# A change to a kernel

A Trainium2 kernel in raw Bass. Each change is traced through the code before it is run; then its result is given, and at the end why.

## The inputs

The reference program's inputs, by name, type and shape:

~~~text
x: float32 [4, 256, 128]
ctx_1024: float32 [4, 512, 128]
mask_Bx1xSxS2_ik1: int32 [4, 1, 256, 512]
L0_xattn_W_out: float32 [128, 128]
L0_xattn_b_out: float32 [128]
L0_ffn_gate_w: float32 [8, 128]
L0_ffn_gate_bias: float32 [8]
L0_ffn_w1: float32 [8, 256, 128]
L0_ffn_w2: float32 [8, 128, 256]
L0_ffn_w3: float32 [8, 256, 128]
L0_ffn_sw1: float32 [256, 128]
L0_ffn_sw2: float32 [128, 256]
L0_ffn_sw3: float32 [256, 128]
~~~

## The kernel

This version passes the check below. Parts that the changes do not touch are left out, as marked.

~~~python
from contextlib import ExitStack
import numpy as np
import concourse.bass as bass
from concourse import mybir
F32 = mybir.dt.float32
BF16 = mybir.dt.bfloat16
I32 = mybir.dt.int32
U32 = mybir.dt.uint32
F32R = mybir.dt.float32r
ALU = mybir.AluOpType
ACT = mybir.ActivationFunctionType
AX = mybir.AxisListType
P = 128
B, SQ, D, SK = 4, 256, 128, 512
HEADS, DH = 16, 8
GH = 4
GROUPS = HEADS // GH
STEPS = B * GROUPS
KT = SK // P
QT = SQ // P
TOK = B * SQ
TT = TOK // P
E, INTER, TOPK = 8, 256, 2
MT = INTER // P
HALF = 512
NHALF = TOK // HALF
HT = HALF // P
EPS = 1e-5
MASKED = -99957650920014020608.0
SCALE = 1.0 / float(np.sqrt(DH))
LOWEST = -3.0e38
MINUS_ONES = 0xBF80BF80
K_PARTS = [0, 0, 0, 1, 1, 2]
Q_PARTS = [0, 1, 2, 0, 1, 0]
SLOTS = len(K_PARTS)
SHIFT_ROW = 64
SUM_ROW = DH
C_ID, C_LT = 0, P
C_W = P + E * E
W_SLOTS = 5
UNITS = ([(e, 0) for e in range(W_SLOTS)] + [(e, 1) for e in range(1, W_SLOTS)]
         + [(e, h) for e in range(W_SLOTS, E + 1) for h in range(NHALF)] + [(0, 1)])
LAST = len(UNITS) - 1
CUT = LAST - 1
LAG = 2
def routed(v):
    return sum(e > 0 for e, _ in UNITS[:v])
def split_behind(v):
    e = W_SLOTS + (v - W_SLOTS - LAG) // 2
    return e if v >= W_SLOTS + LAG and (v - W_SLOTS - LAG) % 2 == 0 and e <= E else None
def gated(v, m=MT - 1):
    return v + 1 if v < CUT else CUT + MT * (v - CUT) + m + 1
def slot(e):
    return 1 + (e - 1) % (W_SLOTS - 1) if e else 0
def last_unit(e):
    return max(v for v, (f, _) in enumerate(UNITS) if f == e)
def half_units(h):
    return [v for v, (_, g) in enumerate(UNITS) if g == h]
def build(nc, xT, ctxT, ctx, mask, wo, bo, gateT, gbias, ffn, cst, outT, comb):
    with ExitStack() as st:
        def sb(name, shape, dt=F32):
            return st.enter_context(nc.sbuf_tensor(name, shape, dt))
        def sem(name):
            return st.enter_context(nc.semaphore(name))
        def sems(name, n=2):
            return [sem(f"{name}{i}") for i in range(n)]
        cs = sb("cs", [P, C_W])
        ident = cs[:, C_ID:C_ID + P]
        mean_w = sb("mean_w", [P, P])[:]
        ones = sb("ones", [P, P])[:]
        lower = cs[:, C_LT:C_LT + E * E]
# ... lines 72 to 75 left out
        mask_i = sb("mask_i", [P, 2 * QT, SK], I32)
        mask_b = sb("mask_b", [P, B * QT, SK], BF16)
        wo_sb = sb("wo_sb", [P, D])
        bo_sb = sb("bo_sb", [P, 1])
# ... lines 80 to 82 left out
        q_part = sb("q_part", [P, 3, SQ], BF16)
        k_rest = sb("k_rest", [P, SK])
        q_rest = sb("q_rest", [P, SQ])
        k_st = [sb(f"k_st{i}", [P, HEADS, SK], BF16) for i in range(2)]
        q_st = [sb(f"q_st{i}", [P, HEADS, SQ], BF16) for i in range(2)]
        v_st = sb("v_st", [P, GROUPS, KT, GH, 32])
        junk = sb("junk", [P, QT, SK], BF16)
# ... lines 90 to 98 left out
        dif = [sb(f"dif{i}", [P, SQ]) for i in range(2)]
# ... lines 100 to 104 left out
        qn = sb("qn", [P, SQ])
        x1 = sb("x1", [P, TOK])
# ... lines 107 to 117 left out
        cwT = sb("cwT", [E * HT, P])
        w_raw = [sb(f"w_raw{i}", [P, 3 * INTER]) for i in range(2)]
        w_p = [[sb(f"w_p{i}_{r}", [P, 3 * INTER], F32R)[:] for r in range(2)] for i in range(W_SLOTS - 2)]
        words = k_st[0][:].rearrange("p h k -> p (h k)").bitcast(F32R)
        w_p += [[words[:, 3 * INTER * (2 * i + r):3 * INTER * (2 * i + r + 1)] for r in range(2)] for i in range(2)]
        g_p = [[sb(f"g_p{i}_{r}", [P, MT, HALF], F32R) for r in range(2)] for i in range(2)]
        def reuse(i):
            return prob[0][:, i].rearrange("p j q -> p (j q)")
        sil = [reuse(0), reuse(1)]
        gat = [reuse(2), reuse(3)]
        cb = [prob[1][:, i, 0:HALF // SQ].rearrange("p j q -> p (j q)") for i in range(3)]
        ps = st.enter_context(nc.psum_tensor("ps", [P, 8, 512], F32))
        MAXB, PVB, MISC = 4, 6, 7
        H3 = [2, 4]
        def H1(v):
            return 0 if v else MAXB
        YB = 6
        cst_in, x0_in, x_in, k0_in, k_in, v_in, m0_in, m_in, wo_in, gate_in = [
            sem(n) for n in "cst_in x0_in x_in k0_in k_in v_in m0_in m_in wo_in gate_in".split()]
        k_stacked, q_stacked, shift_in = sems("k_stacked"), sems("q_stacked"), sems("shift_in")
        stack_zero, ones_ok = sems("stack_zero"), sems("ones_ok")
        consts_ok = sem("consts_ok")
        identb_ok, v_placed, v_zero, mask_ok = sem("identb_ok"), sem("v_placed"), sem("v_zero"), sem("mask_ok")
        kp_chain, kp_ok, qp_chain, qp_ok = sem("kp_chain"), sem("kp_ok"), sem("qp_chain"), sem("qp_ok")
        max_scored, max_taken = sem("max_scored"), sem("max_taken")
        sp_chain, sp_ok, srow_ok = sem("sp_chain"), sem("sp_ok"), sem("srow_ok")
        scored, exp_ok = sem("scored"), sem("exp_ok")
        pv_ok, pv_copied, pvt_ok, rsum_ok, on_ok = sem("pv_ok"), sem("pv_copied"), sem("pvt_ok"), sem("rsum_ok"), sem("on_ok")
        misc_written, oT_ok, x1_ok = sem("misc_written"), sem("oT_ok"), sem("x1_ok")
        dif_ok, sq_ok, var_ok = sems("dif_ok"), sems("sq_ok"), sems("var_ok")
        rstd_ok, diag_ok, norm_ok = sems("rstd_ok"), sems("diag_ok"), sems("norm_ok")
        xh_ok, xl_ok = sem("xh_ok"), sem("xl_ok")
        lg_ok, r_chain, ex_in, ex_ok, cw_ok, cwT_ok = (
# ... lines 151 to 156 left out
        gat_ok, gh_ok, gl0_ok, gl_ok, y_ok, ot_ok, out_done = (
            sem("gat_ok"), sem("gh_ok"), sem("gl0_ok"), sem("gl_ok"), sem("y_ok"), sem("ot_ok"), sem("out_done"))
        def low_ready(v, m=MT - 1):
            return (gl_ok, gated(v, m) - 1) if v else (gl0_ok, 1)
        def misc_ops(n, u, place):
# ... lines 162 to 180 left out
        VALUES_AT = {0: (0, 1), 1: (2, 3)}
        TURN_AT = 3
        SPLIT_AT = [(4, 1), (5, 0), (9, 0), (13, 0), (14, 1)]
# ... lines 184 to 188 left out
        misc_at = {op: i for i, op in enumerate(misc_all)}
        block = st.enter_context(nc.Block())
        @block.sync
        def _(sp):
            sp.dma_start(xt[:, 0:SQ], xT[:, 0:SQ]).then_inc(x0_in, 16)
            sp.dma_start(cs[:], cst).then_inc(cst_in, 16)
            sp.dma_start(mask_i[:, 0:QT, :], mask[0:SQ].rearrange("(t p) k -> p t k", p=P)).then_inc(m0_in, 16)
            def stack(b):
                i = b % 2
                if b >= 2:
                    sp.wait_ge(scored, KT * GROUPS * (b - 1))
                else:
                    sp.wait_ge(stack_zero[i], 2)
                for parts, st, part_of, stacked, chain, done in (
                        (K_PARTS, k_st[i], k_part, k_stacked[i], kp_chain, kp_ok),
                        (Q_PARTS, q_st[i], q_part, q_stacked[i], qp_chain, qp_ok)):
                    for part, ready in enumerate([(chain, 3 * b + 1), (chain, 3 * b + 3), (done, b + 1)]):
                        sp.wait_ge(*ready)
                        for s in range(SLOTS):
                            if parts[s] == part:
                                sp.dma_start(st[DH * s:DH * s + DH, :, :], part_of[:, part, :]).then_inc(stacked, 16)
            stack(0)
            sp.dma_start(xt[:, SQ:], xT[:, SQ:]).then_inc(x_in, 16)
            sp.dma_start(mask_i[:, QT:, :], mask[SQ:2 * SQ].rearrange("(t p) k -> p t k", p=P)).then_inc(m_in, 16)
            for e in range(2):
                sp.dma_start(w_raw[e][:], ffn[e]).then_inc(w_in[e], 16)
            for b in range(1, B):
                stack(b)
                if b + 1 < B:
                    sp.wait_ge(mask_ok, b)
                    i = (b + 1) % 2
                    sp.dma_start(mask_i[:, QT * i:QT * (i + 1), :],
                                 mask[SQ * (b + 1):SQ * (b + 2)].rearrange("(t p) k -> p t k", p=P)
                                 ).then_inc((m0_in, m_in)[i], 16)
            def load_w(e):
                sp.wait_ge(wl_ok, e - 1)
                sp.dma_start(w_raw[e % 2][:], ffn[e]).then_inc(w_in[e % 2], 16)
            def load_cb(v):
                e, h = UNITS[v]
                k = routed(v)
                if k >= 3:
                    sp.wait_ge(scaled_ok, k - 2)
                sp.dma_start(cb[k % 3], comb[e - 1:e, HALF * h:HALF * (h + 1)].broadcast_to([P, HALF])
                             ).then_inc(cb_in[k % 3], 16)
            def store_comb(h):
                sp.wait_ge(cwT_ok, h + 1)
                sp.dma_start(comb[:, HALF * h:HALF * (h + 1)].rearrange("e (t p) -> e t p", p=P), cwT[:]
                             ).then_inc(comb_out, 16)
                sp.wait_ge(comb_out, 16 * (h + 1))
            for e in range(2, W_SLOTS):
                load_w(e)
            store_comb(0)
            load_w(W_SLOTS)
            sp.wait_ge(pv_ok, STEPS)
            for v in range(1, W_SLOTS):
                load_cb(v)
            store_comb(1)
            for v in range(W_SLOTS, LAST):
                load_cb(v)
                if split_behind(v) and split_behind(v) < E:
                    load_w(split_behind(v) + 1)
            for h in range(NHALF):
                sp.wait_ge(ot_ok, h + 1)
                sp.dma_start(outT[:, h * HALF:(h + 1) * HALF], x1[:, h * HALF:(h + 1) * HALF]).then_inc(out_done, 16)
            sp.wait_ge(out_done, 16 * NHALF)
        @block.scalar
        def _(act):
            act.dma_start(kT[:, 0, :], ctxT[0]).then_inc(k0_in, 16)
            def square(i, b):
                act.wait_ge(dif_ok[i], b + 1)
                nc.scalar.activation(sq[i][:], dif[i][:], ACT.Square).then_inc(sq_ok[i], 1)
            square(0, 0)
            for first in (x0_in, cst_in, k0_in, m0_in):
                act.wait_ge(first, 16)
            act.dma_start(vN[:], ctx.rearrange("(t p) d -> p t d", p=P)).then_inc(v_in, 16)
            act.dma_start(kT[:, 1:, :], ctxT[1:].rearrange("b d k -> d b k")).then_inc(k_in, 16)
            act.dma_start(wo_sb[:], wo).then_inc(wo_in, 16)
# ... lines 266 to 268 left out
            def shift_row(n):
                b, g = divmod(n, GROUPS)
                act.wait_ge(misc_written, misc_at["shift", n] + 1)
                if n >= 2:
                    act.wait_ge(shift_in[n % 2], 16 * (n // 2))
                nc.scalar.copy(s_row[:, n % 2, :], ps[0:3 * GH, MISC, 0:SQ // 2].bitcast(BF16)).then_inc(srow_ok, 1)
                act.wait_ge(srow_ok, n + 1)
                if g == 0 and b >= 2:
                    act.wait_ge(scored, KT * GROUPS * (b - 1))
                if n == 0:
# ... lines 279 to 283 left out
            def pv_copy(n):
                act.wait_ge(pv_ok, n + 1)
                if n:
                    act.wait_ge(pvt_ok, n)
                nc.scalar.copy(pv_sb[:], ps[:, PVB, 0:SQ]).then_inc(pv_copied, 1)
            def oT_copy(b):
                act.wait_ge(misc_written, misc_at["oT", b] + 1)
                nc.scalar.copy(oT[:], ps[:, MISC, 0:SQ]).then_inc(oT_ok, 1)
            def cwT_copy(h):
                act.wait_ge(misc_written, misc_at["cwT", h] + 1)
                if h:
                    act.wait_ge(comb_out, 16 * h)
                nc.scalar.copy(cwT[:], ps[0:E * HT, MISC, 0:P]).then_inc(cwT_ok, 1)
            def route_exp(h):
                act.wait_ge(ex_in, h + 1)
                nc.scalar.activation(ex[:], ex[:], ACT.Exp).then_inc(ex_ok, 1)
            def x_high(b):
                act.wait_ge(norm_ok[1], b + 1)
                c = slice(SQ * b, SQ * (b + 1))
                nc.scalar.copy(xn2_p[0][:, c], xn2[:, c]).then_inc(xh_ok, 1)
            def w_high(e):
                act.wait_ge(w_in[e % 2], 16 * (e // 2 + 1))
                if e == 3:
                    act.wait_ge(scored, KT * GROUPS * (B - 1))
                if e >= W_SLOTS:
                    act.wait_ge(y_ok, last_unit(e - W_SLOTS + 1) + 1)
                nc.scalar.copy(w_p[slot(e)][0], w_raw[e % 2][:]).then_inc(wh_ok, 1)
            def misc_use(what, i):
                if what == "shift":
                    shift_row(i)
                if what == "mean1":
                    square(0, i)
                if what == "mean2":
                    square(1, i)
                if what == "oT":
                    oT_copy(i)
                if what == "cwT":
                    cwT_copy(i)
# ... lines 322 to 342 left out
            def silu(v):
                act.wait_ge(h1_ok, v + 1)
                if v >= 2:
                    act.wait_ge(gat_ok, v - 1)
                nc.scalar.activation(sil[v % 2], ps[:, H1(v):H1(v) + MT, :].rearrange("p m t -> p (m t)"),
                                     ACT.Silu).then_inc(sil_ok, 1)
            def gate_high(v):
                act.wait_ge(gat_ok, v + 1)
                if v >= 2:
                    act.wait_ge(y_ok, v - 1)
                nc.scalar.copy(g_p[v % 2][0][:].rearrange("p m t -> p (m t)"), gat[v % 2]).then_inc(gh_ok, 1)
            pv_copy(STEPS - 1)
            silu(0)
# ... lines 356 to 367 left out
            cwT_copy(1)
            for v in range(5, LAST):
                silu(v)
                gate_high(v - 1)
                if split_behind(v):
                    w_high(split_behind(v))
            def gate_high_tile(v, m):
                act.wait_ge(gat_ok, gated(v, m))
                if m == 0:
                    act.wait_ge(y_ok, v - 1)
                nc.scalar.copy(g_p[v % 2][0][:, m, :], gat[v % 2][:, HALF * m:HALF * (m + 1)]).then_inc(gh_ok, 1)
            for m in range(MT):
                gate_high_tile(CUT, m)
            for m in range(MT):
                act.wait_ge(h1_ok, LAST + m + 1)
                nc.scalar.activation(sil[LAST % 2][:, HALF * m:HALF * (m + 1)], ps[:, m, :], ACT.Silu).then_inc(sil_ok, 1)
            for m in range(MT):
                gate_high_tile(LAST, m)
        @block.gpsimd
        def _(pool):
            G = nc.gpsimd
            G.memset(mhalf[:], -0.5).then_inc(v_zero, 1)
            G.memset(k_st[0][:].bitcast(U32), 0).then_inc(stack_zero[0], 1)
            pool.wait_ge(stack_zero[0], 2)
            G.memset(k_st[0][SHIFT_ROW:SHIFT_ROW + 3, :, :].bitcast(U32), MINUS_ONES).then_inc(ones_ok[0], 1)
            pool.wait_ge(ones_ok[0], 1)
            pool.wait_ge(v_zero, 1)
            def power(i, b):
                pool.wait_ge(var_ok[i], b + 1)
                G.tensor_tensor(rstd[i][:], vareps[i][:], mhalf[:], ALU.pow).then_inc(rstd_ok[i], 1)
            def split_q(b):
                pool.wait_ge(norm_ok[0], b + 1)
                pool.wait_ge(q_stacked[(b - 1) % 2], 16 * SLOTS * ((b - 1) // 2 + 1))
                G.tensor_copy(q_part[:, 0, :], qn[:]).then_inc(qp_chain, 1)
                pool.wait_ge(qp_chain, 3 * b + 1)
                G.tensor_tensor(q_rest[:], qn[:], q_part[:, 0, :], ALU.subtract).then_inc(qp_chain, 1)
                pool.wait_ge(qp_chain, 3 * b + 2)
                G.tensor_copy(q_part[:, 1, :], q_rest[:]).then_inc(qp_chain, 1)
                pool.wait_ge(qp_chain, 3 * b + 3)
                G.tensor_tensor(q_part[:, 2, :], q_rest[:], q_part[:, 1, :], ALU.subtract).then_inc(qp_ok, 1)
            def split_k(b):
                pool.wait_ge(k_stacked[(b - 1) % 2], 16 * SLOTS * ((b - 1) // 2 + 1))
                G.tensor_copy(k_part[:, 0, :], kT[:, b, :]).then_inc(kp_chain, 1)
                pool.wait_ge(kp_chain, 3 * b + 1)
                G.tensor_tensor(k_rest[:], kT[:, b, :], k_part[:, 0, :], ALU.subtract).then_inc(kp_chain, 1)
                pool.wait_ge(kp_chain, 3 * b + 2)
                G.tensor_copy(k_part[:, 1, :], k_rest[:]).then_inc(kp_chain, 1)
                pool.wait_ge(kp_chain, 3 * b + 3)
                G.tensor_tensor(k_part[:, 2, :], k_rest[:], k_part[:, 1, :], ALU.subtract).then_inc(kp_ok, 1)
            def shift_parts(n):
                i = n % 2
                pool.wait_ge(max_taken, QT * GH * (n + 1))
                if n >= 2:
                    pool.wait_ge(srow_ok, n - 1)
# ... lines 422 to 429 left out
            def place_v(n):
                b, g = divmod(n, GROUPS)
                if n >= GROUPS:
                    pool.wait_ge(pv_ok, n - GROUPS + 1)
                G.tensor_copy(
                    v_st[:, g, :, :, 0:DH],
                    vN[:, KT * b:KT * b + KT, GH * DH * g:GH * DH * (g + 1)].rearrange("p t (j d) -> p t j d", d=DH)
                ).then_inc(v_placed, 1)
            def split_x(b):
                pool.wait_ge(norm_ok[1], b + 1)
                c = slice(SQ * b, SQ * (b + 1))
                G.tensor_copy(xn2_p[0][:, c], xn2[:, c]).then_inc(xh_ok, 1)
                pool.wait_ge(xh_ok, b + 1)
                G.tensor_tensor(xn2_p[1][:, c], xn2[:, c], xn2_p[0][:, c].bitcast(F32), ALU.subtract).then_inc(xl_ok, 1)
            def w_low(e):
                pool.wait_ge(wh_ok, e + 1)
                i = slot(e)
                G.tensor_tensor(w_p[i][1], w_raw[e % 2][:], w_p[i][0].bitcast(F32), ALU.subtract).then_inc(wl_ok, 1)
            power(0, 0)
            G.memset(v_st[:], 0.0).then_inc(v_zero, 1)
            pool.wait_ge(v_zero, 2)
            G.memset(v_st[:, :, :, :, SUM_ROW:SUM_ROW + 1], 1.0).then_inc(v_zero, 1)
            G.memset(k_st[1][:].bitcast(U32), 0).then_inc(stack_zero[1], 1)
            pool.wait_ge(stack_zero[1], 2)
            G.memset(k_st[1][SHIFT_ROW:SHIFT_ROW + 3, :, :].bitcast(U32), MINUS_ONES).then_inc(ones_ok[1], 1)
            pool.wait_ge(ones_ok[1], 1)
            pool.wait_ge(v_zero, 3)
            shift_parts(0)
            power(0, 1)
            shift_parts(1)
            pool.wait_ge(v_in, 16)
            place_v(0)
# ... lines 462 to 464 left out
            for n in range(STEPS):
                b, g = divmod(n, GROUPS)
                for u in range(KT):
                    for what, i in misc_ops(n, u, "a"):
# ... lines 469 to 485 left out
            def scale(v):
                k = routed(v)
                pool.wait_ge(cb_in[k % 3], 16 * (k // 3 + 1))
                pool.wait_ge(sil_ok, v + 1)
                s = sil[v % 2].rearrange("p (m t) -> p m t", m=MT)
                G.tensor_tensor(s, s, cb[k % 3].unsqueeze(1).broadcast_to([P, MT, HALF]), ALU.mult
                                ).then_inc(scaled_ok, 1)
# ... lines 493 to 495 left out
            G.tensor_tensor(g_p[0][1][:].rearrange("p m t -> p (m t)"), gat[0],
                            g_p[0][0][:].bitcast(F32).rearrange("p m t -> p (m t)"), ALU.subtract).then_inc(gl0_ok, 1)
            scale(2)
            scale(3)
# ... lines 500 to 505 left out
        def _(dve):
            V = nc.vector
            def norm_dif(i, b):
                src = (xt, x1)[i]
                dve.wait_ge(misc_written, misc_at[f"mean{i + 1}", b] + 1)
                if i == 1:
                    dve.wait_ge(x1_ok, b + 1)
                V.tensor_tensor(dif[i][:], src[:, SQ * b:SQ * (b + 1)], ps[:, MISC, 0:SQ],
                                ALU.subtract).then_inc(dif_ok[i], 1)
            def norm_var(i, b):
                dve.wait_ge(misc_written, misc_at[f"var{i + 1}", b] + 1)
                V.tensor_scalar(vareps[i][:], ps[:, MISC, 0:QT], EPS, None, ALU.add).then_inc(var_ok[i], 1)
            def norm_diag(i, b):
                dve.wait_ge(rstd_ok[i], b + 1)
                for t in range(QT):
                    ins = V.tensor_scalar(diag[i][:, t, :], ident, rstd[i][:, t:t + 1], None, ALU.mult)
                ins.then_inc(diag_ok[i], 1)
            def norm_out(i, b):
                dve.wait_ge(misc_written, misc_at[f"bc{i + 1}", b] + 1)
                if i == 0 and b:
                    dve.wait_ge(qp_ok, b)
                out = (qn[:], xn2[:, SQ * b:SQ * (b + 1)])[i]
                V.tensor_tensor(out, dif[i][:], ps[:, MISC, 0:SQ], ALU.mult).then_inc(norm_ok[i], 1)
            def masks(b):
                dve.wait_ge((m0_in, m_in)[b % 2], 16 * (b // 2 + 1))
                i = b % 2
                V.tensor_scalar(mask_b[:, QT * b:QT * (b + 1), :], mask_i[:, QT * i:QT * (i + 1), :], 0.0, MASKED,
                                ALU.is_equal, ALU.mult).then_inc(mask_ok, 1)
            def row_max(n, j, tiles=range(QT)):
                b = n // GROUPS
                if n >= 2 and j == 0 and tiles[0] == 0:
                    dve.wait_ge(sp_ok, n - 1)
                for t in tiles:
                    dve.wait_ge(max_scored, QT * (GH * n + j) + t + 1)
                    V.tensor_tensor_reduce(out=junk[:, t, :], in0=ps[:, MAXB + t, :], in1=mask_b[:, QT * b + t, :],
                                           scale=1.0, scalar=LOWEST, op0=ALU.add, op1=ALU.max,
                                           accum_out=rmax[:, n % 2, t, j:j + 1]).then_inc(max_taken, 1)
            def normalize(n):
                b, g = divmod(n, GROUPS)
                dve.wait_ge(pvt_ok, n + 1)
                o = ps[:, PVB, SQ:2 * SQ].rearrange("p (t j d) -> p t j d", t=QT, j=GH)
                V.reciprocal(rsum[:], o[:, :, :, SUM_ROW]).then_inc(rsum_ok, 1)
                dve.wait_ge(rsum_ok, n + 1)
                if g == 0 and b:
                    dve.wait_ge(misc_written, misc_at["oT", b - 1] + 1)
                V.tensor_tensor(o_nat[:, :, GH * g:GH * (g + 1), :], o[:, :, :, 0:DH],
                                rsum[:].unsqueeze(3).broadcast_to([P, QT, GH, DH]), ALU.mult).then_inc(on_ok, 1)
            def residual(b):
                dve.wait_ge(misc_written, misc_at["wout", b] + 1)
                if b == 0:
                    dve.wait_ge(wo_in, 32)
                V.scalar_tensor_tensor(out=x1[:, SQ * b:SQ * (b + 1)], in0=ps[:, MISC, 0:SQ], scalar=bo_sb[:, 0:1],
                                       in1=xt[:, SQ * b:SQ * (b + 1)], op0=ALU.add, op1=ALU.add).then_inc(x1_ok, 1)
            def gate_copy(b):
                dve.wait_ge(misc_written, misc_at["gate", b] + 1)
                V.tensor_copy(lg[:, QT * b:QT * (b + 1), :],
                              ps[:, MISC, 0:QT * E].rearrange("p (t e) -> p t e", e=E)).then_inc(lg_ok, 1)
            def misc_use(what, i):
                if what in ("mean1", "mean2"):
                    norm_dif(int(what[-1]) - 1, i)
                if what in ("var1", "var2"):
                    norm_var(int(what[-1]) - 1, i)
                if what in ("bc1", "bc2"):
                    norm_out(int(what[-1]) - 1, i)
                if what == "wout":
                    residual(i)
                if what == "gate":
                    gate_copy(i)
            def split(part, rest, src, chain, done, before=0):
                V.tensor_copy(part[:, 0, :], src).then_inc(chain, 1)
                dve.wait_ge(chain, before + 1)
                V.tensor_tensor(rest[:], src, part[:, 0, :], ALU.subtract).then_inc(chain, 1)
                dve.wait_ge(chain, before + 2)
                V.tensor_copy(part[:, 1, :], rest[:]).then_inc(chain, 1)
                dve.wait_ge(chain, before + 3)
                V.tensor_tensor(part[:, 2, :], rest[:], part[:, 1, :], ALU.subtract).then_inc(done, 1)
            steps = [0]
            def link(ins):
                steps[0] += 1
                ins.then_inc(r_chain, 1)
                dve.wait_ge(r_chain, steps[0])
            def route_scores(h):
                dve.wait_ge(lg_ok, 2 * (h + 1))
                l = lg[:, HT * h:HT * (h + 1), :]
                link(V.tensor_reduce(r1[:], l, AX.X, ALU.max))
                V.tensor_tensor(ex[:], l, r1[:].unsqueeze(2).broadcast_to([P, HT, E]), ALU.subtract).then_inc(ex_in, 1)
            def route_weights(h):
                dve.wait_ge(ex_ok, h + 1)
                if h == 0:
                    dve.wait_ge(gate_in, 32)
                link(V.tensor_reduce(r1[:], ex[:], AX.X, ALU.add))
                link(V.reciprocal(r1[:], r1[:]))
                link(V.tensor_tensor(scr[:], ex[:], r1[:].unsqueeze(2).broadcast_to([P, HT, E]), ALU.mult))
                link(V.tensor_tensor(bia[:], scr[:], gb_sb[:].unsqueeze(1).broadcast_to([P, HT, E]), ALU.add))
                other = bia[:].unsqueeze(2).broadcast_to([P, HT, E, E])
# ... lines 601 to 606 left out
                link(V.tensor_tensor(gtm[:], gtm[:], eqm[:], ALU.add))
                link(V.tensor_reduce(rank[:], gtm[:], AX.X, ALU.add))
                if h:
                    dve.wait_ge(misc_written, misc_at["cwT", h - 1] + 1)
                V.scalar_tensor_tensor(out=cw[:].rearrange("p e t -> p t e"), in0=rank[:], scalar=float(TOPK),
                                       in1=scr[:], op0=ALU.is_lt, op1=ALU.mult).then_inc(cw_ok, 1)
            V.memset(mean_w, 1.0 / D).then_inc(consts_ok, 1)
            V.memset(ones, 1.0).then_inc(consts_ok, 1)
            V.memset(q_st[0][:].bitcast(U32), 0).then_inc(stack_zero[0], 1)
            dve.wait_ge(x0_in, 16)
            norm_dif(0, 0)
            dve.wait_ge(k0_in, 16)
            V.tensor_copy(k_part[:, 0, :], kT[:, 0, :]).then_inc(kp_chain, 1)
            dve.wait_ge(kp_chain, 1)
            V.tensor_tensor(k_rest[:], kT[:, 0, :], k_part[:, 0, :], ALU.subtract).then_inc(kp_chain, 1)
            norm_var(0, 0)
            dve.wait_ge(kp_chain, 2)
            V.tensor_copy(k_part[:, 1, :], k_rest[:]).then_inc(kp_chain, 1)
            dve.wait_ge(kp_chain, 3)
            V.tensor_tensor(k_part[:, 2, :], k_rest[:], k_part[:, 1, :], ALU.subtract).then_inc(kp_ok, 1)
            dve.wait_ge(cst_in, 16)
            norm_diag(0, 0)
            V.tensor_copy(identb[:, 0, :], ident).then_inc(identb_ok, 1)
            V.tensor_copy(identb[:, 1, :], ident).then_inc(identb_ok, 1)
            norm_out(0, 0)
            dve.wait_ge(norm_ok[0], 1)
            split(q_part, q_rest, qn[:], qp_chain, qp_ok)
            masks(0)
            V.memset(q_st[1][:].bitcast(U32), 0).then_inc(stack_zero[1], 1)
            dve.wait_ge(k_in, 16)
            dve.wait_ge(k_stacked[0], 16 * SLOTS)
            split(k_part, k_rest, kT[:, 1, :], kp_chain, kp_ok, 3)
            dve.wait_ge(mask_ok, 1)
            for j in range(GH):
                row_max(0, j)
            misc_use("mean1", 1)
            row_max(1, 0)
            row_max(1, 1)
            row_max(1, 2)
# ... lines 646 to 648 left out
            for n in range(STEPS):
                b, g = divmod(n, GROUPS)
                for u in range(KT):
                    if n + 2 < STEPS:
                        if u == 0 and (n + 2) % GROUPS == 0:
                            dve.wait_ge(mask_ok, (n + 2) // GROUPS + 1)
                        row_max(n + 2, u, [0])
# ... lines 656 to 674 left out
            def gate_unit(v):
                dve.wait_ge(h3_ok, v + 1)
                if UNITS[v][0]:
                    dve.wait_ge(scaled_ok, routed(v + 1))
                else:
                    dve.wait_ge(sil_ok, v + 1)
                if v >= 2:
                    dve.wait_ge(*low_ready(v - 2))
                bank = H3[v % 2]
                V.tensor_tensor(gat[v % 2], sil[v % 2], ps[:, bank:bank + MT, :].rearrange("p m t -> p (m t)"),
                                ALU.mult).then_inc(gat_ok, 1)
            def gate_low(v):
                dve.wait_ge(gh_ok, v + 1)
                V.tensor_tensor(g_p[v % 2][1][:].rearrange("p m t -> p (m t)"), gat[v % 2],
                                g_p[v % 2][0][:].bitcast(F32).rearrange("p m t -> p (m t)"),
                                ALU.subtract).then_inc(gl_ok, 1)
# ... lines 691 to 708 left out
            for v in range(4, CUT):
                gate_unit(v)
                gate_low(v)
            for v in range(CUT, LAST + 1):
                tiles = [slice(HALF * m, HALF * (m + 1)) for m in range(MT)]
                dve.wait_ge(h3_ok, v + 1)
                dve.wait_ge(*low_ready(v - 2))
                for m in range(MT):
                    if v == LAST:
                        dve.wait_ge(sil_ok, LAST + m + 1)
                    else:
                        dve.wait_ge(scaled_ok, routed(v + 1))
                    V.tensor_tensor(gat[v % 2][:, tiles[m]], sil[v % 2][:, tiles[m]], ps[:, H3[v % 2] + m, :],
                                    ALU.mult).then_inc(gat_ok, 1)
                for m in range(MT):
                    dve.wait_ge(gh_ok, gated(v, m))
                    V.tensor_tensor(g_p[v % 2][1][:, m, :], gat[v % 2][:, tiles[m]],
                                    g_p[v % 2][0][:, m, :].bitcast(F32), ALU.subtract).then_inc(gl_ok, 1)
            for h in range(NHALF):
                dve.wait_ge(y_ok, half_units(h)[-1] + 1)
                V.tensor_tensor(x1[:, h * HALF:(h + 1) * HALF], ps[:, YB + h, :], x1[:, h * HALF:(h + 1) * HALF],
                                ALU.add).then_inc(ot_ok, 1)
        @block.tensor
        def _(pe):
            T = nc.tensor
            READ = {"mean1": dif_ok[0], "mean2": dif_ok[1], "var1": var_ok[0], "var2": var_ok[1], "bc1": norm_ok[0],
                    "bc2": norm_ok[1], "shift": srow_ok, "wout": x1_ok, "gate": lg_ok, "oT": oT_ok, "cwT": cwT_ok}
            def misc_free(k):
                if k:
                    what, i = misc_all[k - 1]
                    pe.wait_ge(READ[what], i + 1)
            def misc_op(what, i):
                misc_free(misc_at[what, i])
                out = ps[:, MISC, :]
                if what in ("mean1", "mean2"):
                    src = xt if what == "mean1" else x1
                    if what == "mean1":
                        pe.wait_ge(*((x_in, 16) if i else (x0_in, 16)))
                    else:
                        pe.wait_ge(x1_ok, i + 1)
                    ins = T.matmul(out[:, 0:SQ], mean_w, src[:, SQ * i:SQ * (i + 1)], start=True, stop=True)
                if what in ("var1", "var2"):
                    z = int(what[-1]) - 1
# ... lines 752 to 767 left out
                if what == "wout":
                    if i == 0:
                        pe.wait_ge(wo_in, 32)
                    pe.wait_ge(oT_ok, i + 1)
                    ins = T.matmul(out[:, 0:SQ], wo_sb[:], oT[:], start=True, stop=True)
                if what == "gate":
                    if i == 0:
                        pe.wait_ge(gate_in, 32)
                    pe.wait_ge(norm_ok[1], i + 1)
                    for t in range(QT):
                        ins = T.matmul(out[:, E * t:E * (t + 1)], xn2[:, SQ * i + P * t:SQ * i + P * (t + 1)], gate_sb[:],
                                       start=True, stop=True)
                if what == "cwT":
                    pe.wait_ge(cw_ok, i + 1)
                    ins = T.transpose(out[0:E * HT, 0:P], cw[:].rearrange("p e t -> p (e t)"), ident)
                ins.then_inc(misc_written, 1)
            def max_scores(n, j, tiles=range(QT)):
                b, g = divmod(n, GROUPS)
                if g == 0 and j == 0 and tiles[0] == 0:
                    pe.wait_ge(ones_ok[b % 2], 1)
                    pe.wait_ge(k_stacked[b % 2], 16 * SLOTS * (b // 2 + 1))
                    pe.wait_ge(q_stacked[b % 2], 16 * SLOTS * (b // 2 + 1))
                h = GH * g + j
                for t in tiles:
                    r = QT * (GH * n + j) + t
                    if r >= QT:
                        pe.wait_ge(max_taken, r - QT + 1)
                    T.matmul(ps[:, MAXB + t, :], q_st[b % 2][:, h, P * t:P * (t + 1)], k_st[b % 2][:, h, :],
                             start=True, stop=True).then_inc(max_scored, 1)
            def scores(n, u):
                b, g = divmod(n, GROUPS)
                if u == 0:
                    pe.wait_ge(shift_in[n % 2], 16 * (n // 2 + 1))
                if KT * n + u >= 2:
                    pe.wait_ge(exp_ok, KT * n + u - 1)
                for a in range(2):
                    out = ps[:, 2 * (u % 2) + a, :]
                    for c in range(2):
                        h = GH * g + 2 * a + c
                        T.matmul(out[:, SQ * c:SQ * (c + 1)], k_st[b % 2][:, h, P * u:P * (u + 1)], q_st[b % 2][:, h, :],
                                 start=(c == 0), stop=False, skip_group_check=True)
                    for t in range(QT):
                        ins = T.matmul(out.rearrange("p (c q) -> p c q", c=2)[:, :, P * t:P * (t + 1)],
                                       mask_b[:, QT * b + t, P * u:P * (u + 1)], identb[:],
                                       start=False, stop=(t == QT - 1), skip_group_check=True)
                ins.then_inc(scored, 1)
            def values(n, tiles):
                pe.wait_ge(exp_ok, KT * n + tiles[-1] + 1)
                if tiles[0] == 0:
                    pe.wait_ge(v_placed, n + 1)
                    if n:
                        pe.wait_ge(on_ok, n)
                for u in tiles:
                    for j in range(GH):
                        ins = T.matmul(ps[32 * j:32 * j + 32, PVB, 0:SQ], v_st[:, n % GROUPS, u, j, :],
                                       prob[n % 2][:, u, j, :], start=(u == 0), stop=(u == KT - 1),
                                       skip_group_check=True)
                if tiles[-1] == KT - 1:
                    ins.then_inc(pv_ok, 1)
            def transpose_out(n):
                pe.wait_ge(pv_copied, n + 1)
                for t in range(QT):
                    ins = T.transpose(ps[:, PVB, SQ + P * t:SQ + P * (t + 1)], pv_sb[:, P * t:P * (t + 1)], ident)
                ins.then_inc(pvt_ok, 1)
            def three(bank, lhs, rhs, start=True, stop=True):
                for k, (a, b) in enumerate([(0, 0), (0, 1), (1, 0)]):
                    ins = T.matmul(ps[:, bank, :], lhs[a], rhs[b], start=start and k == 0, stop=stop and k == 2,
                                   skip_group_check=True)
                return ins
            def w_part(v, first):
                w = w_p[slot(UNITS[v][0])]
                return [w[r][:, first:first + P] for r in range(2)]
            def h1(v, tiles=range(MT)):
                e, h = UNITS[v]
                pe.wait_ge(wl_ok, e + 1)
                pe.wait_ge(xl_ok, 2 * (h + 1))
                if v == 1:
                    pe.wait_ge(exp_ok, KT * STEPS - 1)
                if v > 1:
                    pe.wait_ge(sil_ok, v)
                x = [xn2_p[r][:, HALF * h:HALF * (h + 1)] for r in range(2)]
                for m in tiles:
                    ins = three(H1(v) + m, w_part(v, P * m), x)
                    if m == MT - 1 or v == LAST:
                        ins.then_inc(h1_ok, 1)
            pe.wait_ge(consts_ok, 2)
            misc_op("mean1", 0)
            misc_op("var1", 0)
            misc_op("bc1", 0)
            pe.wait_ge(identb_ok, 2)
            pe.wait_ge(cst_in, 16)
# ... lines 859 to 868 left out
            for n in range(STEPS):
                for u in range(KT):
                    if (n, u) == (STEPS - 1, 0):
                        pe.wait_ge(max_taken, QT * GH * STEPS)
                        h1(0)
                    if n + 2 < STEPS:
# ... lines 875 to 880 left out
                    if u == TURN_AT and n:
                        transpose_out(n - 1)
                    if u in VALUES_AT and n:
                        values(n - 1, VALUES_AT[u])
                    for op in misc_ops(n, u, "b"):
                        misc_op(*op)
            def h3(v, tiles=range(MT)):
                h = UNITS[v][1]
                if v >= 2:
                    pe.wait_ge(gat_ok, v - 1)
                elif v == 1:
                    pe.wait_ge(sil_ok, 1)
                else:
                    pe.wait_ge(exp_ok, KT * STEPS)
                x = [xn2_p[r][:, HALF * h:HALF * (h + 1)] for r in range(2)]
                for m in tiles:
                    ins = three(H3[v % 2] + m, w_part(v, INTER + P * m), x)
                if tiles[-1] == MT - 1:
                    ins.then_inc(h3_ok, 1)
            def down(v):
                h = UNITS[v][1]
                for m in range(MT):
                    pe.wait_ge(*low_ready(v, m))
                    ins = three(YB + h, w_part(v, 2 * INTER + P * m), [g_p[v % 2][r][:, m, :] for r in range(2)],
                                start=(v == half_units(h)[0] and m == 0), stop=(v == half_units(h)[-1] and m == MT - 1))
                ins.then_inc(y_ok, 1)
            last = B - 1
            values(STEPS - 1, range(KT - 1))
            values(STEPS - 1, [KT - 1])
            h1(1, [0])
            transpose_out(STEPS - 1)
            h1(1, [1])
            misc_op("oT", last)
            h3(0, [0])
            misc_op("wout", last)
            h3(0, [1])
            misc_op("mean2", last)
            h3(1)
# ... lines 919 to 944 left out
def kernel(**inputs):
# ... lines 946 to 949 left out
    def up(w, sw):
        return np.concatenate([sw[None], w]).transpose(0, 2, 1)[:, order]
    def down(w, sw):
        w = np.concatenate([sw[None], w])[:, order].transpose(0, 2, 1)
        return w.reshape(E + 1, MT, P, D).transpose(0, 2, 1, 3).reshape(E + 1, P, MT * D)
# ... lines 955 to 967 left out
    args = [nc.dram_tensor(k, v.shape, mybir.dt.from_np(v.dtype), kind="ExternalInput").ap() for k, v in arrays.items()]
    out = nc.dram_tensor("out_0_dram", (P, TOK), F32, kind="ExternalOutput").ap()
    comb = nc.dram_tensor("comb_dram", (E, TOK), F32, kind="Internal").ap()
# ... lines 971 to 977 left out
~~~

## The check

Each version is built for the chip and then run in the instruction-level simulator with its race detector on. The run must end, and the outputs must be finite and agree with the reference within bounds. A version can fail by a data race, a semaphore race, a deadlock, NaN or inf, wrong values, a read of memory that it has not written, or a refusal by the build. The simulator fills memory that was never written with NaN and refuses most reads of bytes that still belong to an earlier tile.

## Change 1, to the kernel above

~~~diff
--- before.py
+++ after.py
@@ -56,6 +56,8 @@
     return max(v for v, (f, _) in enumerate(UNITS) if f == e)
 def half_units(h):
     return [v for v, (_, g) in enumerate(UNITS) if g == h]
+OUTPUTS = [(slice(0, HALF), half_units(0)[-1] + 1)] + [
+    (slice(HALF + SQ * i, HALF + SQ * (i + 1)), LAST + 1 + i) for i in range(HALF // SQ)]
 def build(nc, xT, ctxT, ctx, mask, wo, bo, gateT, gbias, ffn, cst, outT, comb):
     with ExitStack() as st:
         def sb(name, shape, dt=F32):
@@ -129,6 +131,8 @@
         ps = st.enter_context(nc.psum_tensor("ps", [P, 8, 512], F32))
         MAXB, PVB, MISC = 4, 6, 7
         H3 = [2, 4]
+        def max_bank(n, j, t):
+            return (2 if n < 2 and j % 2 else MAXB) + t
         def H1(v):
             return 0 if v else MAXB
         YB = 6
@@ -247,10 +251,10 @@
                 load_cb(v)
                 if split_behind(v) and split_behind(v) < E:
                     load_w(split_behind(v) + 1)
-            for h in range(NHALF):
-                sp.wait_ge(ot_ok, h + 1)
-                sp.dma_start(outT[:, h * HALF:(h + 1) * HALF], x1[:, h * HALF:(h + 1) * HALF]).then_inc(out_done, 16)
-            sp.wait_ge(out_done, 16 * NHALF)
+            for i, (c, _) in enumerate(OUTPUTS):
+                sp.wait_ge(ot_ok, i + 1)
+                sp.dma_start(outT[:, c], x1[:, c]).then_inc(out_done, 16)
+            sp.wait_ge(out_done, 16 * len(OUTPUTS))
         @block.scalar
         def _(act):
             act.dma_start(kT[:, 0, :], ctxT[0]).then_inc(k0_in, 16)
@@ -389,8 +393,6 @@
             G.memset(mhalf[:], -0.5).then_inc(v_zero, 1)
             G.memset(k_st[0][:].bitcast(U32), 0).then_inc(stack_zero[0], 1)
             pool.wait_ge(stack_zero[0], 2)
-            G.memset(k_st[0][SHIFT_ROW:SHIFT_ROW + 3, :, :].bitcast(U32), MINUS_ONES).then_inc(ones_ok[0], 1)
-            pool.wait_ge(ones_ok[0], 1)
             pool.wait_ge(v_zero, 1)
             def power(i, b):
                 pool.wait_ge(var_ok[i], b + 1)
@@ -446,6 +448,9 @@
                 i = slot(e)
                 G.tensor_tensor(w_p[i][1], w_raw[e % 2][:], w_p[i][0].bitcast(F32), ALU.subtract).then_inc(wl_ok, 1)
             power(0, 0)
+            pool.wait_ge(rstd_ok[0], 1)
+            G.memset(k_st[0][SHIFT_ROW:SHIFT_ROW + 3, :, :].bitcast(U32), MINUS_ONES).then_inc(ones_ok[0], 1)
+            pool.wait_ge(ones_ok[0], 1)
             G.memset(v_st[:], 0.0).then_inc(v_zero, 1)
             pool.wait_ge(v_zero, 2)
             G.memset(v_st[:, :, :, :, SUM_ROW:SUM_ROW + 1], 1.0).then_inc(v_zero, 1)
@@ -537,7 +542,9 @@
                     dve.wait_ge(sp_ok, n - 1)
                 for t in tiles:
                     dve.wait_ge(max_scored, QT * (GH * n + j) + t + 1)
-                    V.tensor_tensor_reduce(out=junk[:, t, :], in0=ps[:, MAXB + t, :], in1=mask_b[:, QT * b + t, :],
+                    if n < 2 and n + j:
+                        dve.wait_ge(max_taken, QT * (GH * n + j - 1) + t + 1)
+                    V.tensor_tensor_reduce(out=junk[:, t, :], in0=ps[:, max_bank(n, j, t), :], in1=mask_b[:, QT * b + t, :],
                                            scale=1.0, scalar=LOWEST, op0=ALU.add, op1=ALU.max,
                                            accum_out=rmax[:, n % 2, t, j:j + 1]).then_inc(max_taken, 1)
             def normalize(n):
@@ -571,8 +578,9 @@
                     residual(i)
                 if what == "gate":
                     gate_copy(i)
-            def split(part, rest, src, chain, done, before=0):
-                V.tensor_copy(part[:, 0, :], src).then_inc(chain, 1)
+            def split(part, rest, src, chain, done, before=0, high=True):
+                if high:
+                    V.tensor_copy(part[:, 0, :], src).then_inc(chain, 1)
                 dve.wait_ge(chain, before + 1)
                 V.tensor_tensor(rest[:], src, part[:, 0, :], ALU.subtract).then_inc(chain, 1)
                 dve.wait_ge(chain, before + 2)
@@ -628,9 +636,11 @@
             norm_diag(0, 0)
             V.tensor_copy(identb[:, 0, :], ident).then_inc(identb_ok, 1)
             V.tensor_copy(identb[:, 1, :], ident).then_inc(identb_ok, 1)
+            dve.wait_ge(misc_written, misc_at["bc1", 0] + 1)
+            V.tensor_tensor(q_part[:, 0, :], dif[0][:], ps[:, MISC, 0:SQ], ALU.mult).then_inc(qp_chain, 1)
             norm_out(0, 0)
             dve.wait_ge(norm_ok[0], 1)
-            split(q_part, q_rest, qn[:], qp_chain, qp_ok)
+            split(q_part, q_rest, qn[:], qp_chain, qp_ok, high=False)
             masks(0)
             V.memset(q_st[1][:].bitcast(U32), 0).then_inc(stack_zero[1], 1)
             dve.wait_ge(k_in, 16)
@@ -724,10 +734,10 @@
                     dve.wait_ge(gh_ok, gated(v, m))
                     V.tensor_tensor(g_p[v % 2][1][:, m, :], gat[v % 2][:, tiles[m]],
                                     g_p[v % 2][0][:, m, :].bitcast(F32), ALU.subtract).then_inc(gl_ok, 1)
-            for h in range(NHALF):
-                dve.wait_ge(y_ok, half_units(h)[-1] + 1)
-                V.tensor_tensor(x1[:, h * HALF:(h + 1) * HALF], ps[:, YB + h, :], x1[:, h * HALF:(h + 1) * HALF],
-                                ALU.add).then_inc(ot_ok, 1)
+            for c, y_there in OUTPUTS:
+                dve.wait_ge(y_ok, y_there)
+                h, first = divmod(c.start, HALF)
+                V.tensor_tensor(x1[:, c], ps[:, YB + h, first:first + c.stop - c.start], x1[:, c], ALU.add).then_inc(ot_ok, 1)
         @block.tensor
         def _(pe):
             T = nc.tensor
@@ -790,14 +800,17 @@
                 h = GH * g + j
                 for t in tiles:
                     r = QT * (GH * n + j) + t
-                    if r >= QT:
-                        pe.wait_ge(max_taken, r - QT + 1)
-                    T.matmul(ps[:, MAXB + t, :], q_st[b % 2][:, h, P * t:P * (t + 1)], k_st[b % 2][:, h, :],
+                    ring = QT * (2 if n < 2 else 1)
+                    if r >= ring:
+                        pe.wait_ge(max_taken, r - ring + 1)
+                    T.matmul(ps[:, max_bank(n, j, t), :], q_st[b % 2][:, h, P * t:P * (t + 1)], k_st[b % 2][:, h, :],
                              start=True, stop=True).then_inc(max_scored, 1)
             def scores(n, u):
                 b, g = divmod(n, GROUPS)
                 if u == 0:
                     pe.wait_ge(shift_in[n % 2], 16 * (n // 2 + 1))
+                if (n, u) == (0, 1):
+                    pe.wait_ge(max_taken, QT * GH * 2)
                 if KT * n + u >= 2:
                     pe.wait_ge(exp_ok, KT * n + u - 1)
                 for a in range(2):
@@ -829,9 +842,9 @@
                 for t in range(QT):
                     ins = T.transpose(ps[:, PVB, SQ + P * t:SQ + P * (t + 1)], pv_sb[:, P * t:P * (t + 1)], ident)
                 ins.then_inc(pvt_ok, 1)
-            def three(bank, lhs, rhs, start=True, stop=True):
+            def three(bank, lhs, rhs, start=True, stop=True, columns=slice(HALF)):
                 for k, (a, b) in enumerate([(0, 0), (0, 1), (1, 0)]):
-                    ins = T.matmul(ps[:, bank, :], lhs[a], rhs[b], start=start and k == 0, stop=stop and k == 2,
+                    ins = T.matmul(ps[:, bank, columns], lhs[a], rhs[b], start=start and k == 0, stop=stop and k == 2,
                                    skip_group_check=True)
                 return ins
             def w_part(v, first):
@@ -901,9 +914,13 @@
                 h = UNITS[v][1]
                 for m in range(MT):
                     pe.wait_ge(*low_ready(v, m))
-                    ins = three(YB + h, w_part(v, 2 * INTER + P * m), [g_p[v % 2][r][:, m, :] for r in range(2)],
-                                start=(v == half_units(h)[0] and m == 0), stop=(v == half_units(h)[-1] and m == MT - 1))
-                ins.then_inc(y_ok, 1)
+                    end = v == half_units(h)[-1] and m == MT - 1
+                    pieces = [slice(SQ * i, SQ * (i + 1)) for i in range(HALF // SQ)] if v == LAST and end else [slice(HALF)]
+                    for c in pieces:
+                        ins = three(YB + h, w_part(v, 2 * INTER + P * m), [g_p[v % 2][r][:, m, c] for r in range(2)],
+                                    start=(v == half_units(h)[0] and m == 0), stop=end, columns=c)
+                        if m == MT - 1:
+                            ins.then_inc(y_ok, 1)
             last = B - 1
             values(STEPS - 1, range(KT - 1))
             values(STEPS - 1, [KT - 1])
~~~

### Trace

1. Hunks in order.
 - `OUTPUTS`: column slices of `x1`/`outT` with a `y_ok` threshold each.
 - `max_bank`: banks 2,3 for odd `j` at `n < 2`, otherwise 4,5.
 - Sync tail: one store per `OUTPUTS` entry, on `ot_ok` and `out_done`.
 - Pool: the `MINUS_ONES` memset of `k_st[0]` rows 64..66 moves behind `power(0, 0)` and a wait on `rstd_ok[0]`.
 - `row_max`: a self-wait on `max_taken`, and the new bank.
 - `split`: a `high` switch. The DVE prologue writes `q_part[:, 0, :]` from `dif[0]` and bank 7.
 - DVE tail: one add per `OUTPUTS` entry, from bank 6 or 7.
 - PE `max_scores`: a ring of 4 or 2 tiles. `scores(0, 1)` waits for `max_taken` 16.
 - `three`: a `columns` argument. `down`: the last tile of unit `LAST` in two pieces, with one `y_ok` increment each.

2. The `OUTPUTS` numbers. `UNITS` holds 5 entries (0..4,0), 4 entries (1..4,1), 8 entries for e = 5..8, and (0,1). That is 18 units, so `LAST` = 17 and `CUT` = 16. `half_units(0)[-1]` = 15 and `half_units(1)[-1]` = 17. The entries are (0:512, 16), (512:768, 18) and (768:1024, 19). `if m == MT - 1: ins.then_inc(y_ok, 1)` gives one increment for each of units 0..16, hence 17. Unit 17 at m = 0 gives none, and at m = 1 gives 18 and then 19. Counts agree. Sync waits for `ot_ok` 1, 2, 3 and `out_done` 48, which matches three stores of 16.

3. Moved memset. `pool.wait_ge(stack_zero[0], 2)` still stands ahead of it, so the zero memset of `k_st[0]` has landed. Could a stack DMA touch rows 64..66? `st[DH * s:DH * s + DH, :, :]` with s = 0..5 covers rows 0..47, so no. Could the later position deadlock? `power(0, 0)` needs `var_ok[0]` 1, which DVE gives after PE's `misc_op("var1", 0)`. PE reaches that op before any `pe.wait_ge(ones_ok[b % 2], 1)` in `max_scores`. The wait `rstd_ok[0]` 1 follows its own increment in the queue. No cycle.

4. Prologue product. `V.tensor_tensor(q_part[:, 0, :], dif[0][:], ps[:, MISC, 0:SQ], ALU.mult)` has one PSUM input and a bf16 SBUF output, which is legal. The `bc1` wait stands directly before it. `dif[0]` was written before `dif_ok[0]`, which ACT's square waited for; that square feeds the variance chain behind `rstd_ok[0]` and `diag_ok[0]`. `qp_chain` becomes 1 here, and `split(..., high=False)` waits for 1, then adds 2 and 3. Sync's waits 3*0+1 and 3*0+3 and Pool's later 3*b+1 keep their meaning. `qn` is covered by `dve.wait_ge(norm_ok[0], 1)`. The rounding is of the same fp32 product, so values stay equal.

5. Does PE's release of bank 7 on `norm_ok[0]` cover the new earlier read? The read sits ahead of `norm_out` on DVE. The Trainium skill describes that queue as strict FIFO, and the next op does not start until the pipe has emptied, so the increment from `norm_out` follows the read. Closed.

6. Max ring, `n < 2`. PE r = 0,1 use banks 4,5; r = 2,3 banks 2,3; r = 4 returns to bank 4 and waits `max_taken` 1. r = 8 (n=1, j=0) is bank 4, last used by r = 4, and waits 5. r = 10 is bank 2, last used by r = 6, and waits 7. r = 15 waits 12. At n = 2, ring 2: r = 16 in bank 4 waits 15, past its last user r = 12. r = 18 waits 17, past r = 16. Every reuse waits for its own reader.

7. `junk[:, t, :]` was formerly ordered through PE's two-tile ring; now PE runs four tiles ahead. The new wait is `QT * (GH * n + j - 1) + t + 1`. For (0,1,0) it is 1, for (1,0,1) it is 8, for (1,3,1) it is 14. Each names the previous writer of that tile. At n = 2 tile 0, `max_scored` 17 follows PE's wait for 15, so r = 14 is done. `rmax` columns are distinct, and from n = 2 on `sp_ok` guards them.

8. Banks 2,3 against `scores`. `2 * (u % 2) + a` reaches banks 2,3 first at (0,1), now after `max_taken` 16, which is all of n = 0 and 1. `scores(0, 0)` uses banks 0,1. Can 16 arrive? Pool's `shift_parts(1)` already needs 16 before its main loop, and DVE's loop begins with `row_max(n + 2, ...)`, so the rest of n = 1 precedes it. The call for (1,3) and PE's prologue (859 to 868) are left out. No printed line makes the n = 1 maxima depend on `scores(0, 1)`.

9. `down` for units before 17. `pieces` is `[slice(HALF)]`, so the matmuls are as before. At v = 17, m = 0 the full bank 7 accumulates. At m = 1, c = 0:256 gets three matmuls with start False, then c = 256:512 gets three. No `first_mm` is issued, so the earlier sums stay and each column receives all its terms. The right operand `g_p[1][r][:, 1, c]` is 256 wide and matches.

10. Tail overlap. PE's lines at v = 17, m = 1 are `for c in pieces: ins = three(YB + h, ..., columns=c)` followed by `ins.then_inc(y_ok, 1)`. With h = 1 the bank is 6 + 1 = 7 for both pieces. After the first piece `y_ok` is 18, and PE goes straight on to three more matmuls into bank 7, columns 256:512, on all 128 partitions, with no wait between pieces.
 DVE's second entry passes `dve.wait_ge(y_ok, 18)` and runs `V.tensor_tensor(x1[:, c], ps[:, YB + h, first:first + c.stop - c.start], ...)` with h = 1 and first = 0, reading bank 7, columns 0:256, on all partitions.
 Do disjoint columns help? The Trainium skill (PSUM) says two engines in one bank and one 32-partition quadrant at once raise a collision even at disjoint columns, TensorE write against VectorE read included. It tells authors to guard by bank and quadrant, not by address.

11. Is there any order between that read and the second piece? PE's only waits in `down` are `low_ready(v, m)`, before both pieces. DVE waits for 18, not 19. Neither waits for the other, and the 18 becomes visible exactly while the second piece is beginning. The old code waited for the whole unit, so PE had no later bank 7 write during the read.

12. Other entries of the tail. Entry 0 reads bank 6 after `y_ok` 16 (unit 15, last of half 0), while units 16 and 17 write bank 7. Those are different banks, so it closes. Entry 2 waits for 19, after the last matmul. Its `x1` slice is disjoint from the slice being stored by the second DMA.

13. Weighing. The prologue, the Pool move, the ring and the counts close. The one fault is in bank 7 at the end: a DVE read of columns 0:256 beside PE writes to columns 256:512 of the same bank and quadrants, with nothing ordering them. Bytes are disjoint, so finite correct values are conceivable if only byte overlap is examined; a bank conflict, however, is counted by the check as a race. The forecast is a PSUM bank conflict between the split final `down` and the half-width output add.

Verdict before the run: it fails with a data race (chance of passing: 23 in 100).

### Result

The version failed with a data race.

~~~text
PsumBankConflict: PSUM bank conflict (core 0): DVE READ(ps) and the earlier PE WRITE(ps) both use PSUM bank 7, partitions 0-31, and nothing orders them: the earlier instruction is PE instruction #1341 and engine DVE is only synchronized with PE instructions through #1338.
Prior Instruction I-3500 :  PE Matmult out=[dt.float32@ps_set+3840:[[4096, 128], [1, 256]]] in=[dt.float32r@g_p1_0_set+768:[[1024, 128], [1, 256]], dt.float32r@w_p0_1_set+640:[[768, 128], [1, 128]]] start_tensor_calc=False stop_tensor_calc=True tile_size=(128, 128) tile_position=(0, 0)  update:S[y_ok]++1
Current Instruction I-1634 : DVE TensorTensor wait:S[y_ok]>=18 out=[dt.float32@x1_set+512:[[1024, 128], [1, 256]]] in=[dt.float32@ps_set+3584:[[4096, 128], [1, 256]], dt.float32@x1_set+512:[[1024, 128], [1, 256]]] op=AluOpType.add  update:S[ot_ok]++1
~~~

## Trying a fix

Steps 10 and 11 found this: PE #1341 is the last matmul of the second piece (`ps`+3840, bank 7 column 256), #1338 the last of the first. The `y_ok` 18 in `OUTPUTS` covers only #1338; the add at `ps`+3584 needs 19.

~~~diff
--- before.py
+++ after.py
@@ -58,5 +58,5 @@
     return [v for v, (_, g) in enumerate(UNITS) if g == h]
 OUTPUTS = [(slice(0, HALF), half_units(0)[-1] + 1)] + [
-    (slice(HALF + SQ * i, HALF + SQ * (i + 1)), LAST + 1 + i) for i in range(HALF // SQ)]
+    (slice(HALF + SQ * i, HALF + SQ * (i + 1)), LAST + HALF // SQ) for i in range(HALF // SQ)]
 def build(nc, xT, ctxT, ctx, mask, wo, bo, gateT, gbias, ffn, cst, outT, comb):
     with ExitStack() as st:
~~~

Both adds from bank 7 now wait for `y_ok` 17 + 2 = 19, which only the second piece's last matmul gives, so no PE write remains beside them. The two adds and stores stay split, with `ot_ok` still reaching 3 and `out_done` 48. PE never waits for these adds, so no cycle arises. The remaining risk is a fault that the early stop hid, such as a semaphore check after the tail; little printed there suggests one. Chance of passing: 92 in 100.

The patched version passed the check.

The run confirms the simulated ordering of the bank 7 adds; the patched version was not run on a chip. That PE writes nothing to bank 7 after the second piece, and does not wait for the adds, rests partly on lines 919 to 944, which are left out; the passing run bears it out in the simulator. The patch cures the fault. It gives up overlapping the first of these adds with the second piece, but keeps both adds and stores. No printed wait now needs `y_ok` 18 as a separate threshold, so `pieces` and `columns` in `down` could go too, if the threshold went back to 18, since `y_ok` would then end at 18 and a wait for 19 would never be met.

## Why change 1 failed

PSUM accesses by two engines must be ordered by bank and quadrant, as the message and the PSUM page named in step 10 both have it. Before the change, `half_units(h)[-1] + 1` made the add wait for the whole last unit.

A chip is exposed too: that page measured `PSUM_COLLISION` for such an overlap, with mostly wrong data for the reader. This kernel was not run on one.

The trace in hindsight. The forecast was right, by the true cause. Steps 10 and 11 decided it. The recounts of units, `y_ok` thresholds, the ring waits and the `junk` waits in steps 2, 6 and 7 hold.

Step 5 is too strong: "the next op does not start until the pipe has emptied". The Trainium skill (VectorE) adds that a next op that is not held starts earlier. The strict FIFO wording, which the PSUM page gives for this queue, is what the closing has left to rest on.

Step 8 rested partly on left-out lines, the (1,3) call and PE's prologue. The patched version leaves the prologue product, the moved memset and the four-tile ring as they were, and it passed in the simulator. That settles those doubts there, not on a chip.

To carry over. When the last matmuls into a PSUM bank are cut into column pieces so that another engine can start reading early, check that every PE write to the same bank and quadrants is either covered by the semaphore value the reader waits for or ordered after the read; disjoint columns do not help.
